# A change to a kernel

A Trainium2 kernel in Tile. Each change is traced through the code before it is run; then its result is given, and at the end why.

## The inputs

From the reference program:

~~~python
kernel_name = 'mk_adj_resnorm_d2_adj_64_d89787'
def setup_inputs(seed: int = 0):
    np.random.seed(seed)
    _w = jnp.asarray
    def _rec_inputs():
        import jax
        import jax.numpy as jnp
        _gk = jax.random.key(seed)
        x = -0.0002928 + 1 * jax.random.normal(jax.random.fold_in(_gk, 1), (8, 2048, 64), jnp.float32)
        _a = jax.random.bernoulli(jax.random.fold_in(_gk, 2), 0.00195312, (2048, 2048))
        _a = jnp.logical_or(_a, jnp.swapaxes(_a, -1, -2))
        _a = jnp.logical_or(_a, jnp.eye(2048, dtype=bool))
        _af = _a.astype(jnp.float32)
        _af = _af / jnp.maximum(_af.sum(-1, keepdims=True), 1.0)
        adj = _af
        return x, adj
    x, adj = _rec_inputs()
    def _L0_gnn_setup():
        import jax, jax.numpy as jnp
        import numpy as np
        key = jax.random.key(seed)
        ks = jax.random.split(key, 5)
        B, N, IN, OUT, K, D = (32, 2048, 64, 64, 3, 16)
        x = jax.random.normal(ks[0], (B, N, IN), dtype=jnp.float32)
        A = jax.random.uniform(ks[1], (N, N), dtype=jnp.float32)
        A = A / jnp.sum(A, axis=-1, keepdims=True)
        embedding = jax.random.normal(ks[2], (N, D), dtype=jnp.float32) * 0.3
        weight = jax.random.normal(ks[3], (D, K, IN, OUT), dtype=jnp.float32) * 0.1
        bias = jax.random.normal(ks[4], (D, OUT), dtype=jnp.float32) * 0.1
        return {'x': x, 'A': A, 'embedding': embedding, 'weight': weight, 'bias': bias}
    _L0_gnn_all = _L0_gnn_setup()
    _L0_gnn_in = {k: v for k, v in _L0_gnn_all.items() if k in ('embedding', 'weight', 'bias', )}
    del _L0_gnn_all
    def _L1_gnn_setup():
        import jax, jax.numpy as jnp
        import numpy as np
        B, N, IN_SIZE, K, OUT = (32, 2048, 64, 2, 64)
        NUM_MATRICES = 2 * K + 1
        key = jax.random.key(seed)
        k1, k2, k3, k4 = jax.random.split(key, 4)
        inputs_and_state = jax.random.normal(k1, (B, N, IN_SIZE), dtype=jnp.float32)
        support0 = jax.random.uniform(k2, (N, N), dtype=jnp.float32) / N
        support1 = jax.random.uniform(k3, (N, N), dtype=jnp.float32) / N
        fan_in, fan_out = (IN_SIZE * NUM_MATRICES, OUT)
        std = 1.414 * np.sqrt(2.0 / (fan_in + fan_out))
        weight = jax.random.normal(k4, (fan_in, fan_out), dtype=jnp.float32) * std
        bias = jnp.zeros((OUT,), dtype=jnp.float32)
        return {'inputs_and_state': inputs_and_state, 'support0': support0, 'support1': support1, 'weight': weight, 'bias': bias}
    _L1_gnn_all = _L1_gnn_setup()
    _L1_gnn_in = {k: v for k, v in _L1_gnn_all.items() if k in ('weight', 'bias', )}
    del _L1_gnn_all
    return {
        "x": x,
        "adj": adj,
        "L0_gnn_embedding": _L0_gnn_in["embedding"],
        "L0_gnn_weight": _L0_gnn_in["weight"],
        "L0_gnn_bias": _L0_gnn_in["bias"],
        "L1_gnn_weight": _L1_gnn_in["weight"],
        "L1_gnn_bias": _L1_gnn_in["bias"],
    }
~~~

## The kernel

This version passes the check below. Parts that the changes do not touch are left out, as marked.

~~~python
from contextlib import ExitStack
import concourse.bass as bass
import concourse.tile as tile
from concourse import mybir
from concourse.masks import make_identity
from concourse._compat import with_exitstack
F32 = mybir.dt.float32
F32R = mybir.dt.float32r
I32 = mybir.dt.int32
AF = mybir.ActivationFunctionType
ALU = mybir.AluOpType
AX = mybir.AxisListType
PSUM = bass.MemoryType.PSUM
P = 128
B, N, C = 8, 2048, 64
NT = N // P
D = 16
# ... lines 18 to 24 stand in the diff
def rows(adj, t):
    h, j = divmod(t, NT // 2)
    return adj[h, :, :, j * P : (j + 1) * P].rearrange("k m n -> m k n")
@with_exitstack
def pattern(
    ctx: ExitStack,
    tc: tile.TileContext,
    x: bass.AP,
    xT: bass.AP,
    adj: bass.AP,
    diag: bass.AP,
    rcols: bass.AP,
    bias: bass.AP,
    pack: bass.AP,
    w0: bass.AP,
    out: bass.AP,
    flag: bass.AP,
):
    nc = tc.nc
    def pool(stack, name, bufs, **kw):
        return stack.enter_context(tc.tile_pool(name=name, bufs=bufs, **kw))
    keep = pool(ctx, "fkeep", 1)
    work = pool(ctx, "fwork", 2)
# ... lines 48 to 56 stand in the diff
    work2 = pool(layer0, "fwork2", 2)
    def bank(name):
        return psum.tile([P, 2, 512], F32, tag="ps", name=name)
    z0 = [z0pool.tile([P, B * C], F32, tag=f"z0_{k}", name=f"z0_{k}") for k in range(NT)]
    z1 = keep.tile([P, NT, B * C], F32, tag="z1", name="z1")
    z2 = keep.tile([P, NT, B * C], F32, tag="z2", name="z2")
    z = [z0, [z1[:, t, :] for t in range(NT)], [z2[:, t, :] for t in range(NT)]]
    def bc(s, t):
# ... lines 65 to 75 stand in the diff
    ebias = const.tile([P, NT, C], F32, tag="ebias", name="ebias")
    w = [const.tile([P, D, C], F32, tag=f"w{k}", name=f"w{k}") for k in range(3)]
    v = const.tile([P, 3, C], F32, tag="v", name="v")
# ... lines 79 to 88 stand in the diff
        nc.vector.memset(idle, 0.0)
        for _ in range(WARM):
            nc.tensor.matmul(pb[0][:, 0, :], lhsT=idle[:, :P], rhs=idle[:, P:], start=True, stop=True)
        nc.vector.memset(eps, EPS)
        nc.vector.memset(part, 1.0 / C)
        make_identity(nc, ident)
        for j in range(4):
            for g in range(4):
                q = slice(32 * g, 32 * g + D)
                nc.tensor.matmul(
                    pb[g // 2][:, g % 2, j * C : (j + 1) * C], lhsT=eT[q, j * P : (j + 1) * P], rhs=b0_sb[q],
                    start=True, stop=True, tile_position=(32 * g, 0),
                )
        for h in range(2):
# ... lines 103 to 183 stand in the diff
                nc.tensor.transpose(pt[:, h, j * C : (j + 1) * C], src[q, 2 * j * C : 2 * (j + 1) * C], ident[q, q])
        tt = work2.tile([P, B // 2, P], F32, tag=tag, name=tag)
        nc.scalar.copy(
            tt.rearrange("p j (h n) -> p h j n", h=2), pt[:, :, : B // 2 * C].rearrange("p h (j n) -> p h j n", n=C)
        )
        return tt
    def wide(c):
        return c.unsqueeze(2).to_broadcast([P, B, C])
    def rsqrt(ss):
        def col(name):
            return work.tile(list(ss.shape), F32, tag=f"{name}{ss.shape[1]}", name=name)
        va = col("ln_v")
        nc.vector.scalar_tensor_tensor(va, ss, 1.0 / C, eps.to_broadcast(list(ss.shape)), ALU.mult, ALU.add)
        sd = col("ln_sd")
        nc.scalar.activation(sd, ss, AF.Sqrt, bias=eps, scale=1.0 / C)
        r0 = col("ln_r0")
        nc.vector.reciprocal(r0, sd)
        q = col("ln_q")
        nc.vector.scalar_tensor_tensor(q, r0, -0.5, r0, ALU.mult, ALU.mult)
        nc.vector.tensor_tensor(q, q, va, ALU.mult)
        r = col("ln_r")
        nc.vector.scalar_tensor_tensor(r, q, 1.5, r0, ALU.add, ALU.mult)
        return r
    def square_sums(src, to):
        sq = work.tile([P, B, C], F32, tag="ln_sq", name="sq")
        nc.scalar.activation(sq, src, AF.Square)
        nc.vector.tensor_reduce(to, sq, AX.X, ALU.add)
    def layernorm(src):
        s = work.tile([P, B], F32, tag="ln_s", name="s")
        nc.vector.tensor_reduce(s, src, AX.X, ALU.add)
        nc.vector.tensor_tensor(s, s, part, ALU.mult)
        xc = xcpool.tile([P, B, C], F32, tag="ln_xc", name="xc")
        nc.gpsimd.tensor_tensor(xc, src, wide(s), ALU.subtract)
        ss = work.tile([P, B], F32, tag="ln_ss", name="ss")
        square_sums(xc, ss)
        nc.gpsimd.tensor_tensor(xc, xc, wide(rsqrt(ss)), ALU.mult)
        return xc
    def store(t, r):
        got = xcpool.tile([P, B, C], F32, tag="ln_xc", name="got")
        nc.gpsimd.tensor_tensor(got, bc(2, t), wide(r), ALU.mult)
        nc.scalar.dma_start(out=out[t], in_=got)
    def mix0(t, tt, between):
        acc = work.tile([P, B, C], F32, tag="acc", name="acc")
        for g in range(2):
            part = acc[:, 4 * g : 4 * g + 4, :]
            nc.gpsimd.tensor_tensor(
                part.rearrange("p (j i) c -> p j i c", j=2),
                bc(0, t)[:, 4 * g : 4 * g + 4, :].rearrange("p (i j) c -> p j i c", j=2),
# ... lines 232 to 238 stand in the diff
                for i in range(2):
                    for k in range(3):
                        for j in range(2):
                            q = slice(j * C, (j + 1) * C)
                            nc.tensor.matmul(
                                pm[:, j, i], lhsT=tt[k][q, 2 * g + i, :], rhs=w[k][q, ds, :],
                                start=(k == 0), stop=(k == 2),
                            )
                for d in range(DG):
                    dd = dg * DG + d
                    nc.vector.scalar_tensor_tensor(
# ... lines 250 to 258 stand in the diff
                    nc.tensor.matmul(
                        pm[:, j, i * 3 * C : (i + 1) * 3 * C], lhsT=hT[q, 2 * g + i, :], rhs=v[q],
                        start=True, stop=True,
                    )
            got = pm[:, :, : 6 * C].rearrange("p j (i k c) -> p j i k c", i=2, k=3)
            bs = slice(4 * g, 4 * g + 4)
            for s in range(2):
                nc.scalar.copy(bc(s, t)[:, bs, :].rearrange("p (i j) c -> p j i c", j=2), got[:, :, :, 2 - s, :])
            nc.vector.tensor_tensor(
                bc(2, t)[:, bs, :].rearrange("p (i j) c -> p j i c", j=2), got[:, :, :, 0, :],
# ... lines 269 to 362 stand in the diff
            if t + 1 < NT:
                done["tt"] = operands(t + 1)
        new = t, mix0(t, tt, between)
        tt = done.get("tt")
# ... lines 367 to 375 stand in the diff
        return c
    def check():
        zeros = work.tile([P, NT], F32, tag="zeros", name="zeros")
        nc.vector.tensor_scalar(zeros, rcol, 0.0, None, ALU.is_equal)
        bad = work.tile([P, 1], F32, tag="bad", name="bad")
        nc.vector.tensor_tensor(bad, count("n_nz", nonzero), count("n_eq", equal), ALU.not_equal)
        nc.vector.tensor_add(bad, bad, count("n_0", zeros))
        ones = work.tile([P, 1], F32, tag="ones", name="ones")
        nc.vector.memset(ones, 1.0)
# ... lines 385 to 417 stand in the diff
            for i in range(8):
                k = 8 * c + i
                add_block([a], s[:, i, :], hls[k], k == 0, k == NT - 1)
# ... lines 421 to 427 stand in the diff
            if t == 11:
                late_values["scales"] = rsqrt(sums.rearrange("p t b -> p (t b)"))
# ... lines 430 to 442 stand in the diff
@with_exitstack
def general(
    ctx: ExitStack,
    tc: tile.TileContext,
    x: bass.AP,
    adj: bass.AP,
    bias: bass.AP,
    pack: bass.AP,
    w0: bass.AP,
    out: bass.AP,
):
    nc = tc.nc
    const = ctx.enter_context(tc.tile_pool(name="const", bufs=1))
    zpool = ctx.enter_context(tc.tile_pool(name="z", bufs=1))
    work = ctx.enter_context(tc.tile_pool(name="work", bufs=2))
    apool = ctx.enter_context(tc.tile_pool(name="adj", bufs=SLOTS))
    ps_hop = ctx.enter_context(tc.tile_pool(name="ps_hop", bufs=2, space=PSUM))
    ps_tp = ctx.enter_context(tc.tile_pool(name="ps_tp", bufs=2, space=PSUM))
    ps_mix = ctx.enter_context(tc.tile_pool(name="ps_mix", bufs=2, space=PSUM))
    z = [zpool.tile([P, 2, B, C], F32, tag=f"z{t}", name=f"z{t}") for t in range(NT)]
    ident = const.tile([P, P], F32, tag="ident", name="ident")
    make_identity(nc, ident)
    emb_sb = const.tile([P, NT, D], F32, tag="emb", name="emb_sb")
    ebias = const.tile([P, NT, C], F32, tag="ebias", name="ebias")
    w = [const.tile([P, D, C], F32, tag=f"w{k}", name=f"w{k}") for k in range(3)]
    v = const.tile([P, 3, C], F32, tag="v", name="v")
    bias1 = const.tile([P, C], F32, tag="bias1", name="bias1")
    def load_constants():
        nc.gpsimd.dma_start(out=emb_sb, in_=pack[:, : NT * D].rearrange("p (t d) -> p t d", d=D))
        b0_sb = work.tile([D, C], F32, tag="ln_xc", name="b0_sb")
        nc.gpsimd.dma_start(out=b0_sb, in_=bias[0:D, N // 4 :])
        for g in range(4):
            eT = work.tile([D, N // 4], F32, tag="acc", name=f"eT{g}")
            nc.gpsimd.dma_start(out=eT, in_=bias[32 * g : 32 * g + D, : N // 4])
# ... lines 477 to 482 left out
        wl = work.tile([P, 5, C], F32, tag="ln_sq", name="wl")
        nc.gpsimd.dma_start(
            out=wl, in_=pack[:, NT * D + C :].rearrange("p (k o) -> p k o", k=5)
        )
        w24 = work.tile([P, C], F32, tag="x2", name="w24")
        nc.vector.tensor_add(w24, wl[:, 2, :], wl[:, 4, :])
        nc.vector.tensor_sub(v[:, 0, :], wl[:, 0, :], w24)
        for h in range(2):
            q = slice(h * C, (h + 1) * C)
            nc.vector.tensor_add(v[q, 0, :], v[q, 0, :], ident[q, q])
        nc.vector.tensor_add(v[:, 1, :], wl[:, 1, :], wl[:, 3, :])
        nc.vector.tensor_scalar_mul(v[:, 2, :], w24, 2.0)
        nc.gpsimd.dma_start(out=bias1, in_=pack[:, NT * D : NT * D + C])
    blocks = {}
    def load_block(t, tag):
        a = apool.tile([P, NT, P], F32, tag="a", name=f"a{t}_{tag}")
        nc.sync.dma_start(out=a, in_=rows(adj, t))
# ... lines 500 to 505 left out
    def hop(t, src, ks):
        ph = ps_hop.tile([P, B, C], F32, tag="hop", name="ph")
        for j, k in enumerate(ks):
            nc.tensor.matmul(ph, lhsT=blocks[t][:, k, :], rhs=src(k), start=(j == 0), stop=(j == NT - 1))
        return ph
    def first_sums(slabs):
        accs = [ps_hop.tile([P, B, C], F32, tag="hop", name="ph") for _ in range(2)]
        accs += [ps_tp.tile([P, B, C], F32, tag="tp", name="pt") for _ in range(2)]
        for _ in range(2):
            pm = ps_mix.tile([P, 2, B, C], F32, tag="mix", name="pm")
            accs += [pm[:, 0], pm[:, 1]]
        for k in range(NT):
            for t in range(FIRST):
                nc.tensor.matmul(
                    accs[t], lhsT=slabs[k][:, t, :], rhs=z[k][:, 0], start=(k == 0), stop=(k == NT - 1)
                )
        for t in range(FIRST):
            nc.scalar.copy(z[t][:, 1], accs[t])
    def transpose(src, tag):
        tt = work.tile([P, B // 2, P], F32, tag=tag, name=tag)
        pt = ps_tp.tile([P, B // 2, P], F32, tag="tp", name="pt")
        for j in range(B // 2):
            nc.tensor.transpose(pt[:, j, :], src[:, 2 * j : 2 * j + 2, :], ident)
        nc.scalar.copy(tt, pt)
        return tt
    def layernorm(src):
        def col(name):
            return work.tile([P, B], F32, tag=name, name=name)
        def wide(c):
            return c.unsqueeze(2).to_broadcast([P, B, C])
        s = col("ln_s")
        nc.vector.tensor_reduce(s, src, AX.X, ALU.add)
        nm = col("ln_nm")
        nc.vector.tensor_scalar_mul(nm, s, -1.0 / C)
        xc = work.tile([P, B, C], F32, tag="ln_xc", name="xc")
        nc.gpsimd.tensor_tensor(xc, src, wide(nm), ALU.add)
        sq = work.tile([P, B, C], F32, tag="ln_sq", name="sq")
        nc.scalar.activation(sq, xc, AF.Square)
        ss = col("ln_ss")
        nc.vector.tensor_reduce(ss, sq, AX.X, ALU.add)
        va = col("ln_v")
        nc.vector.tensor_scalar(va, ss, 1.0 / C, EPS, ALU.mult, ALU.add)
# ... lines 548 to 554 left out
        nc.vector.tensor_scalar(q, q, -0.5, 1.5, ALU.mult, ALU.add)
        r = col("ln_r")
        nc.vector.tensor_mul(r, r0, q)
        nc.gpsimd.tensor_tensor(xc, xc, wide(r), ALU.mult)
        return xc
    def mix0(t, tt):
        acc = work.tile([P, B, C], F32, tag="acc", name="acc")
        for g in range(2):
            part = acc[:, 4 * g : 4 * g + 4, :]
            nc.gpsimd.tensor_tensor(
                part.rearrange("p (j i) c -> p j i c", j=2),
                z[t][:, 0, 4 * g : 4 * g + 4, :].rearrange("p (i j) c -> p j i c", j=2),
                ebias[:, t : t + 1, :].unsqueeze(1).to_broadcast([P, 2, 2, C]), ALU.add,
            )
            for dg in range(D // DG):
                ds = slice(dg * DG, (dg + 1) * DG)
                pm = ps_mix.tile([P, 2, 2, DG, C], F32, tag="mix", name="pm")
                for i in range(2):
                    for k in range(3):
                        for j in range(2):
                            q = slice(j * C, (j + 1) * C)
                            nc.tensor.matmul(
                                pm[:, j, i], lhsT=tt[k][q, 2 * g + i, :], rhs=w[k][q, ds, :],
# ... lines 578 to 585 left out
    def project(t, h, u):
        hT = transpose(h, "hT")
        for g in range(2):
            pm = ps_mix.tile([P, 2, 512], F32, tag="mix", name="pu")
            for i in range(2):
                for j in range(2):
                    q = slice(j * C, (j + 1) * C)
                    nc.tensor.matmul(
                        pm[:, j, i * 3 * C : (i + 1) * 3 * C], lhsT=hT[q, 2 * g + i, :], rhs=v[q],
                        start=True, stop=True,
                    )
            got = pm[:, :, : 6 * C].rearrange("p j (i k c) -> p j i k c", i=2, k=3)
            bs = slice(4 * g, 4 * g + 4)
            for k in range(2):
                nc.scalar.copy(u[t][:, k, bs, :].rearrange("p (i j) c -> p j i c", j=2), got[:, :, :, 2 - k, :])
            nc.vector.tensor_tensor(
                z[t][:, 0, bs, :].rearrange("p (i j) c -> p j i c", j=2), got[:, :, :, 0, :],
                bias1.unsqueeze(1).unsqueeze(1).to_broadcast([P, 2, 2, C]), ALU.add,
            )
    ks = list(range(NT))
    with tc.tile_pool(name="slab", bufs=1) as spool:
        slabs = []
        for k in range(NT):
            nc.scalar.dma_start(out=z[k][:, 0], in_=x[k])
            slabs.append(spool.tile([P, FIRST, P], F32, tag=f"s{k}", name=f"s{k}"))
# ... lines 611 to 623 left out
    ks = order
    order = next_order(order)
    behind = mixed = None
    for i, t in enumerate(order):
# ... lines 628 to 636 left out
        if behind is not None:
            mixed = bt, mix0(bt, tt)
# ... lines 639 to 643 left out
    ks = order
# ... lines 645 to 649 left out
    ks = order
    order = next_order(order)
    for i, t in enumerate(order):
        ph = hop(t, lambda k: z[k][:, 1], ks)
        acc = work.tile([P, B, C], F32, tag="acc", name="acc")
# ... lines 655 to 657 left out
def gnn_kernel(tc, x, xT, adj, diag, rcols, bias, pack, w0, out):
    nc = tc.nc
    with tc.tile_pool(name="flag", bufs=1) as fpool:
        flag = fpool.tile([1, 1], I32, tag="flag", name="flag")
        odd = pattern(tc, x, xT, adj, diag, rcols, bias, pack, w0, out, flag)
        with tc.If(odd > 0):
            general(tc, x, adj, bias, pack, w0, out)
def kernel(x, adj, L0_gnn_embedding, L0_gnn_weight, L0_gnn_bias, L1_gnn_weight, L1_gnn_bias):
# ... lines 666 to 670 left out
    def spread(a):
        to = _np.zeros((4, 32, a.shape[2]), a.dtype)
# ... lines 673 to 676 left out
    x, adj, emb = _np.asarray(x), _np.asarray(adj), _np.asarray(L0_gnn_embedding)
# ... lines 678 to 697 left out
    args = [nc.dram_tensor(k, a.shape, mybir.dt.from_np(a.dtype), kind="ExternalInput").ap() for k, a in arrays.items()]
    args.append(nc.dram_tensor("out_0", (NT, P, B, C), F32, kind="ExternalOutput").ap())
# ... lines 700 to 702 left out
    got = r.results[0]["out_0"]
    got = got.reshape(NT, P, 2, 2, 2, C).transpose(2, 4, 3, 0, 1, 5)
    return lay(got.reshape(B, N, C))
~~~

## The check

Each version is built for the chip and then run in the instruction-level simulator with its race detector on. The run must end, and the outputs must be finite and agree with the reference within bounds. A version can fail by a data race, a semaphore race, a deadlock, NaN or inf, wrong values, a read of memory that it has not written, or a refusal by the build. The simulator fills memory that was never written with NaN and refuses most reads of bytes that still belong to an earlier tile. Tile gives a tile its slot at its first write; tiles of one tag take their slots in the order in which the code first writes them, while other ready work may be reordered; a deadlock over slots is found when the kernel is built.

## Change 1, to the kernel above

~~~diff
--- before.py
+++ after.py
@@ -18,7 +18,7 @@
 DG = 4
 EPS = 1e-5
 FIRST = 8
-HL = 3
+HL = 8
 RAW = 6
 WARM = 7
 SLOTS = 3
@@ -48,9 +48,11 @@
     xcpool = pool(ctx, "fxc", 4)
     rawp = pool(ctx, "fraw", RAW)
     spool = pool(ctx, "fs", 4)
+    rowpool = pool(ctx, "frow", 1, side="right")
+    scratch = pool(ctx, "fdram", 1, space=bass.MemoryType.DRAM)
     psum = pool(ctx, "fps", 4, space=PSUM)
     hops = ctx.enter_context(ExitStack())
-    hpool = pool(hops, "fhl", HL, side="right")
+    hpool = pool(ctx, "fhl", HL, side="right")
     z0pool = pool(hops, "fz0", 1, side="right")
     layer0 = ctx.enter_context(ExitStack())
     const = pool(layer0, "fconst", 1)
@@ -65,11 +67,11 @@
         return z[s][t].rearrange("p (b c) -> p b c", c=C)
     rcol = keep.tile([P, NT], F32, tag="rcol", name="rcol")
     equal = keep.tile([P, 2 * NT], F32, tag="equal", name="equal")
-    nonzero = keep.tile([P, 3 * NT], F32, tag="nonzero", name="nonzero")
+    nonzero = keep.tile([P, 2 * NT], F32, tag="nonzero", name="nonzero")
     eps = keep.tile([P, 1], F32, tag="eps", name="eps")
     part = keep.tile([P, B], F32, tag="part", name="part")
-    rrow = const.tile([P, N], F32, tag="rrow", name="rrow")
-    ident = const.tile([P, P], F32, tag="ident", name="ident")
+    rrow = rowpool.tile([P, N], F32, tag="rrow", name="rrow")
+    ident = keep.tile([P, P], F32, tag="ident", name="ident")
     pack_sb = const.tile([P, NT * D + C], F32, tag="pack", name="pack_sb")
     emb_sb = pack_sb[:, : NT * D].rearrange("p (t d) -> p t d", d=D)
     bias1 = pack_sb[:, NT * D :]
@@ -79,10 +81,15 @@
     def load(q, to, src):
         return tc.keep_in_program_order(q.dma_start(out=to, in_=src))
     late_copies = []
+    in_order = []
+    def ordered(ins):
+        if in_order:
+            tc.keep_in_program_order(ins)
     def first_constants():
         load(nc.scalar, z[0][0], x[0].rearrange("n b c -> n (b c)"))
         bias_sb = rawp.tile([P, N // 4 + C], F32, tag="raw", name="bias_sb")
         load(nc.scalar, bias_sb, bias)
+        load(nc.scalar, rcol, rcols)
         eT, b0_sb = bias_sb[:, : N // 4], bias_sb[:, N // 4 :]
         pb = [bank("pb") for _ in range(2)]
         idle = spool.tile([P, 5 * P], mybir.dt.bfloat16, tag="s", name="idle")
@@ -103,81 +110,81 @@
             to = ebias[:, 8 * h : 8 * h + 8, :].rearrange("p (g t) c -> p g (t c)", g=2)
             late_copies.append((to, pb[h][:, :, : 4 * C]))
     wl = work2.tile([P, 5, C], F32, tag="t0", name="wl")
-    loads = [(rcol, rcols), (pack_sb, pack[:, : NT * D + C])]
-    loads += [(wl.rearrange("p k o -> p (k o)"), pack[:, NT * D + C :]), (rrow, diag.to_broadcast([P, N]))]
+    loads = [(pack_sb, pack[:, : NT * D + C]), (wl.rearrange("p k o -> p (k o)"), pack[:, NT * D + C :])]
     loads += [(w[k].rearrange("p d o -> p (d o)"), w0[k]) for k in range(3)]
+    loads += [(rrow, diag.to_broadcast([P, N]))]
     def work_out_weights():
-        nc.vector.tensor_sub(w[0], w[0], w[2])
-        nc.vector.tensor_scalar_mul(w[2], w[2], 2.0)
+        ordered(nc.vector.tensor_sub(w[0], w[0], w[2]))
+        ordered(nc.vector.tensor_scalar_mul(w[2], w[2], 2.0))
         w24 = work2.tile([P, C], F32, tag="w24", name="w24")
-        nc.vector.tensor_add(w24, wl[:, 2, :], wl[:, 4, :])
-        nc.vector.tensor_sub(v[:, 0, :], wl[:, 0, :], w24)
+        ordered(nc.vector.tensor_add(w24, wl[:, 2, :], wl[:, 4, :]))
+        ordered(nc.vector.tensor_sub(v[:, 0, :], wl[:, 0, :], w24))
         for h in range(2):
             q = slice(h * C, (h + 1) * C)
-            nc.vector.tensor_add(v[q, 0, :], v[q, 0, :], ident[q, q])
-        nc.vector.tensor_add(v[:, 1, :], wl[:, 1, :], wl[:, 3, :])
-        nc.vector.tensor_scalar_mul(v[:, 2, :], w24, 2.0)
+            ordered(nc.vector.tensor_add(v[q, 0, :], v[q, 0, :], ident[q, q]))
+        ordered(nc.vector.tensor_add(v[:, 1, :], wl[:, 1, :], wl[:, 3, :]))
+        ordered(nc.vector.tensor_scalar_mul(v[:, 2, :], w24, 2.0))
         mean = work2.tile([P, 4], F32, tag="mean", name="mean")
-        nc.vector.tensor_reduce(mean[:, :3], v, AX.X, ALU.add)
-        nc.vector.tensor_reduce(mean[:, 3:], bias1, AX.X, ALU.add)
-        nc.vector.tensor_scalar_mul(mean, mean, 1.0 / C)
-        nc.vector.tensor_tensor(v, v, mean[:, :3].unsqueeze(2).to_broadcast([P, 3, C]), ALU.subtract)
-        nc.vector.tensor_tensor(bias1, bias1, mean[:, 3:].to_broadcast([P, C]), ALU.subtract)
-    in_order = []
-    def vector(ins):
-        if in_order:
-            tc.keep_in_program_order(ins)
-    def load_slab(k, n0, width):
-        raw = rawp.tile([P, width], F32, tag="raw", name="raw")
+        ordered(nc.vector.tensor_reduce(mean[:, :3], v, AX.X, ALU.add))
+        ordered(nc.vector.tensor_reduce(mean[:, 3:], bias1, AX.X, ALU.add))
+        ordered(nc.vector.tensor_scalar_mul(mean, mean, 1.0 / C))
+        ordered(nc.vector.tensor_tensor(v, v, mean[:, :3].unsqueeze(2).to_broadcast([P, 3, C]), ALU.subtract))
+        ordered(nc.vector.tensor_tensor(bias1, bias1, mean[:, 3:].to_broadcast([P, C]), ALU.subtract))
+    def load_slab(src, shape):
+        raw = rawp.tile(shape, F32, tag="raw", name="raw")
+        load(nc.sync, raw, src)
+        return raw
+    def slab(k, n0, width):
         h, j = divmod(n0, N // 2)
-        tc.keep_in_program_order(nc.sync.dma_start(out=raw, in_=adj[h, k, :, j : j + width]))
-        return raw
+        return load_slab(adj[h, k, :, j : j + width], [P, width])
     def places(raw):
         s = spool.tile(list(raw.shape), F32R, tag="s", name="s")
-        vector(nc.vector.tensor_scalar(s, raw, 0.0, None, ALU.not_equal))
+        ordered(nc.vector.tensor_scalar(s, raw, 0.0, None, ALU.not_equal))
         return s
-    def places_equal(raw, n0, count):
-        s = spool.tile(list(raw.shape), F32R, tag="s", name="s")
-        nc.vector.scalar_tensor_tensor(
-            s, raw, 0.0, rrow[:, n0 : n0 + raw.shape[1]], ALU.add, ALU.is_equal, accum_out=count
+    def test(k, h):
+        raw = slab(k, h * HALF, HALF)
+        r, count = rrow[:, h * HALF : (h + 1) * HALF], equal[:, h * NT + k : h * NT + k + 1]
+        return lambda: ordered(
+            nc.vector.scalar_tensor_tensor(raw, raw, 0.0, r, ALU.add, ALU.is_equal, accum_out=count)
         )
-        return s
-    def places_counted(raw, count):
-        s = spool.tile(list(raw.shape), F32R, tag="s", name="s")
-        nc.vector.tensor_scalar(s, raw, 0.0, 0.0, ALU.not_equal, ALU.add, accum_out=count)
-        return s
-    def halves(src, pool=hpool, tag="hl"):
-        hl = pool.tile([P, 2, B * C], F32R, tag=tag, name="hl")
-        nc.scalar.copy(hl[:, 0], src)
-        vector(nc.vector.tensor_tensor(hl[:, 1], src, hl[:, 0], ALU.subtract))
-        return hl
+    def halves(src, to):
+        ordered(nc.scalar.copy(to[0], src))
+        ordered(nc.vector.tensor_tensor(to[1], src, to[0], ALU.subtract))
+        return to
     def add_block(accs, s, hl, first, last):
         for i, a in enumerate(accs):
             for h in range(2):
                 nc.tensor.matmul(
-                    a, lhsT=s[:, i * P : (i + 1) * P], rhs=hl[:, h],
+                    a, lhsT=s[:, i * P : (i + 1) * P], rhs=hl[h],
                     start=(first and h == 0), stop=(last and h == 1),
                 )
-    def run(steps, ahead=2):
-        got = {}
-        for i in range(-ahead, len(steps)):
-            if i + ahead < len(steps):
-                got[i + ahead] = steps[i + ahead][0]()
+    todo = []
+    def run(steps, ahead=2, far=4):
+        features, got = {}, {}
+        for i in range(-far, len(steps)):
+            if i + far < len(steps):
+                features[i + far] = steps[i + far][0]()
+            if 0 <= i + ahead < len(steps):
+                got[i + ahead] = steps[i + ahead][1]()
             if i >= 0:
-                steps[i][1](*got.pop(i))
+                steps[i][2](got.pop(i), features.pop(i))
+                for _ in range(2):
+                    if todo:
+                        todo.pop(0)()
                 yield
     def banks(n):
         pairs = [bank("acc") for _ in range(n // 2)]
         return [p[:, i] for p in pairs for i in range(2)]
-    def evict(s, t, a, on_act):
+    def evict(to, t, a, on_act):
+        r = rcol[:, t : t + 1]
         if on_act:
-            got = work.tile([P, B * C], F32, tag="acc", name="got")
-            nc.scalar.activation(got, a, AF.Copy, scale=rcol[:, t : t + 1])
-            nc.gpsimd.tensor_tensor(z[s][t], z[s][t], got, ALU.add)
+            got = work.tile(list(a.shape), F32, tag="acc", name="got")
+            ordered(nc.scalar.activation(got, a, AF.Copy, scale=r))
+            ordered(nc.gpsimd.tensor_tensor(to, to, got, ALU.add))
         else:
-            nc.vector.scalar_tensor_tensor(z[s][t], a, rcol[:, t : t + 1], z[s][t], ALU.mult, ALU.add)
-    def transpose(src, tag):
-        pt = bank("pt")
+            ordered(nc.vector.scalar_tensor_tensor(to, a, r, to, ALU.mult, ALU.add))
+    def transpose(src, tag, pt=None):
+        pt = bank("pt") if pt is None else pt
         for j in range(B // 2):
             for h in range(2):
                 q = slice(h * C, (h + 1) * C)
@@ -232,7 +239,7 @@
                 ebias[:, t : t + 1, :].unsqueeze(1).to_broadcast([P, 2, 2, C]), ALU.add,
             )
             for dg in range(D // DG):
-                if g == 1 and dg == 2:
+                if g == 1 and dg == D // DG - 1:
                     between()
                 ds = slice(dg * DG, (dg + 1) * DG)
                 pm = bank("pm").rearrange("p j (i d c) -> p j i d c", i=2, d=DG)
@@ -250,9 +257,9 @@
                         part, pm[:, :, :, d, :].rearrange("p j i c -> p (j i) c"), emb_sb[:, t, dd : dd + 1], part, ALU.mult, ALU.add
                     )
         return layernorm(acc)
-    def project(t, hT):
+    def project(t, hT, pus=None):
         for g in range(2):
-            pm = bank("pu")
+            pm = bank("pu") if pus is None else pus[g]
             for i in range(2):
                 for j in range(2):
                     q = slice(j * C, (j + 1) * C)
@@ -269,94 +276,198 @@
                 bias1.unsqueeze(1).unsqueeze(1).to_broadcast([P, 2, 2, C]), ALU.add,
             )
     HALF = N // 2
+    Q = N // 4
+    BC = B * C // 2
+    KK = NT // 2
     first_constants()
-    def hop_x(g, k):
+    sums_of = scratch.tile([KK, 2, P, 4, Q], F32, tag="sums", name="sums_of")
+    S1, S2, S4, S3 = range(4)
+    couple = []
+    def put_together(g, kk):
+        x0, x1 = couple
+        couple.clear()
+        to = z2[:, 4 * (kk % 4) : 4 * (kk % 4) + 4, :]
+        for i, (a, b, op) in enumerate((
+            (x0[:, 1], x1[:, 1], ALU.add), (to[:, S1], x0[:, 0], ALU.subtract),
+            (x1[:, 0], to[:, S2], ALU.subtract), (x0[:, 0], x0[:, 1], ALU.subtract),
+        )):
+            ordered(nc.vector.tensor_tensor(to[:, i], a, b, op))
+        ordered(nc.gpsimd.dma_start(out=sums_of[kk, g], in_=to))
+    def hop_x(g, kk, j):
+        k = kk + KK * j
+        def features():
+            if g == 0 and k > 0:
+                load(nc.sync, z[0][k], x[k].rearrange("n b c -> n (b c)"))
         def operands():
+            hl = [hpool.tile([P, B * C], F32R, tag="hl", name="hl") for _ in range(2)]
             if g == 0 and k == 0:
-                raws = [load_slab(0, j * HALF // 2, HALF // 2) for j in range(2)]
-                hl = halves(z[0][0])
-                in_order.append(True)
-                ss = [places(raw) for raw in raws]
+                s = spool.tile([P, 2, Q], F32R, tag="s", name="s")
+                raws = [load_slab(adj[h, 0, :, :Q], [P, Q]) for h in range(2)]
+                halves(z[0][0], hl)
+                for h in range(2):
+                    ordered(nc.vector.tensor_scalar(s[:, h], raws[h], 0.0, None, ALU.not_equal))
                 for to, src in late_copies:
-                    vector(nc.vector.tensor_copy(to, src))
-                in_order.clear()
-                return ss, hl
-            if g == 0:
-                load(nc.sync, z[0][k], x[k].rearrange("n b c -> n (b c)"))
-            raw = load_slab(k, g * HALF, HALF)
-            if (g or k >= 8) and loads:
-                load(nc.sync, *loads.pop(0))
-            return [places(raw)], halves(z[0][k])
-        def use(ss, hl):
-            if k == 0:
+                    ordered(nc.vector.tensor_copy(to, src))
+                return s, hl
+            raw = load_slab(adj[:, k, :, g * Q : (g + 1) * Q].rearrange("h m n -> m h n"), [P, 2, Q])
+            return places(raw), halves(z[0][k], hl)
+        def use(got, _):
+            s, hl = got
+            if kk == 0 and j == 0:
                 accs[:] = banks(8)
-            n = 8 // len(ss)
-            for j, s in enumerate(ss):
-                add_block(accs[n * j : n * (j + 1)], s, hl, k == 0, k == NT - 1)
-            if k == NT - 1:
+            last = kk == KK - 1 and j == 1
+            add_block(accs, s.rearrange("p h n -> p (h n)"), hl, kk == 0 and j == 0, last)
+            if last:
                 for i, a in enumerate(accs):
-                    t = 8 * g + i
+                    t = 4 * g + i if i < 4 else 4 * g + i + 4
                     if i % 2:
-                        nc.vector.tensor_scalar_mul(z[1][t], a, rcol[:, t : t + 1])
+                        ordered(nc.vector.tensor_scalar_mul(z[1][t], a, rcol[:, t : t + 1]))
                     else:
-                        nc.scalar.activation(z[1][t], a, AF.Copy, scale=rcol[:, t : t + 1])
-                if g == 1:
+                        ordered(nc.scalar.activation(z[1][t], a, AF.Copy, scale=rcol[:, t : t + 1]))
+            seen = work.tile([P, 2, Q], mybir.dt.bfloat16, tag="ln_sq", name="seen")
+            i = g * NT + k
+            ordered(nc.scalar.activation(seen, s, AF.Copy, accum_out=nonzero[:, i : i + 1]))
+            couple.append(s)
+            if j == 1:
+                put_together(g, kk)
+        return features, operands, use
+    M1, M6, M7, M5, M3, M2, M4 = PRODUCTS = (
+        ((0, 0), "B11", None), (S2, "T2", None), (S3, "T3", None), (S1, "T1", (1, 1)),
+        (S4, "B22", (0, 1)), ((0, 1), "B21", (0, 0)), ((1, 1), "T4", (1, 0)),
+    )
+    def seven_products(s, to, done, first=None):
+        sums, kept = [], {}
+        def sum_of_y(kk, name):
+            def quarter(half, b):
+                return z[s][kk + KK * (half - 1)][:, (b - 1) * BC : b * BC]
+            def add(to, a, b, op):
+                ordered(nc.vector.tensor_tensor(to, a, b, op))
+                return to
+            if name[0] == "B":
+                return quarter(int(name[1]), int(name[2]))
+            if name == "T2":
+                if kk % 2 == 0:
+                    tag = "acc" if kk < KK // 2 else "ln_sq"
+                    kept[kk // 2] = work.tile([P, 2, BC], F32, tag=tag, name="t2")
+                y = kept[kk // 2][:, kk % 2]
+                return add(y, add(y, quarter(2, 2), quarter(1, 2), ALU.subtract), quarter(1, 1), ALU.add)
+            y = xcpool.tile([P, BC], F32, tag="ln_xc", name="y")
+            if name == "T4":
+                return add(y, kept[kk // 2][:, kk % 2], quarter(2, 1), ALU.subtract)
+            a, b = (quarter(1, 2), quarter(1, 1)) if name == "T1" else (quarter(2, 2), quarter(1, 2))
+            return add(y, a, b, ALU.subtract)
+        def step(p, kk):
+            which, name, finished = PRODUCTS[p]
+            def features():
+                if first is not None and (p, kk) == (1, 2):
+                    first(*sums[1])
+                hl = hpool.tile([P, 2, BC], F32R, tag="hl", name="hl")
+                return halves(sum_of_y(kk, name), [hl[:, 0], hl[:, 1]])
+            def operands():
+                if isinstance(which, tuple):
+                    S = places(slab(kk + KK * which[1], which[0] * HALF, HALF))
+                else:
+                    S = spool.tile([P, 2, Q], F32, tag="s", name="s")
+                    load(nc.sync, S, sums_of[kk, :, :, which, :].rearrange("g m n -> m g n"))
+                    S = S.rearrange("p g n -> p (g n)").bitcast(F32R)
+                if s == 1 and loads:
+                    load(nc.sync, *loads.pop(0))
+                return S
+            def use(S, hl):
+                if p == 0 and kk == 0:
+                    sums.extend([bank("accT") for _ in range(2)] for _ in range(2))
+                acc = sums[p % 2]
+                for i in range(2):
+                    for h in range(2):
+                        for c in range(2):
+                            nc.tensor.matmul(
+                                acc[i][:, c], lhsT=hl[h][:, i * P : (i + 1) * P], rhs=S[:, c * 512 : (c + 1) * 512],
+                                start=(kk == 0 and h == 0), stop=(kk == KK - 1 and h == 1),
+                            )
+                if kk < KK - 1:
+                    return
+                for i in range(2):
+                    for c in range(2):
+                        todo.append(lambda i=i, c=c: put(acc[i][:, c], i, c))
+                while p == 6 and todo:
+                    todo.pop(0)()
+                if finished is not None:
+                    todo.extend([lambda: None, lambda: None])
+                    done(*finished, acc)
+                if s == 1 and p == 4:
                     work_out_weights()
-        return operands, use
-    def hop_z1(g, k):
-        def operands():
-            i = g * NT + k
-            return places_equal(load_slab(k, g * HALF, HALF), g * HALF, equal[:, i : i + 1]), halves(z[1][k])
-        def use(s, hl):
-            if k == 0:
-                accs[:] = [bank("accT") for _ in range(B // 2)]
-            for i in range(B // 2):
-                for h in range(2):
-                    for c in range(2):
-                        nc.tensor.matmul(
-                            accs[i][:, c], lhsT=hl[:, h, i * P : (i + 1) * P], rhs=s[:, c * 512 : (c + 1) * 512],
-                            start=(k == 0 and h == 0), stop=(k == NT - 1 and h == 1),
-                        )
-            if k == NT - 1:
-                for i in range(B // 2):
-                    for c in range(2):
-                        n0, t0 = g * HALF + c * 512, 8 * g + 4 * c
-                        to = z2[:, t0 : t0 + 4, i * P : (i + 1) * P]
-                        r = rrow[:, n0 : n0 + 512].rearrange("p (t n) -> p t n", n=P)
-                        got = accs[i][:, c].rearrange("p (t n) -> p t n", n=P)
-                        if c == 0:
-                            nc.vector.tensor_tensor(to, got, r, ALU.mult)
-                        else:
-                            nc.scalar.copy(to, got)
-                            nc.gpsimd.tensor_tensor(to, to, r, ALU.mult)
-        return operands, use
+            def put(src, i, c):
+                src = src.rearrange("p (t n) -> p t n", n=P)
+                def add(where, first, op=ALU.add):
+                    ordered(nc.vector.tensor_tensor(to(*where, i, c), to(*first, i, c), src, op))
+                product = PRODUCTS[p]
+                if product is M1:
+                    ordered(nc.scalar.copy(to(0, 0, i, c), src))
+                elif product is M6:
+                    add((0, 1), (0, 0))
+                elif product is M7:
+                    add((1, 0), (0, 1))
+                elif product is M5:
+                    add((1, 1), (1, 0))
+                    add((0, 1), (0, 1))
+                else:
+                    add(finished, finished, ALU.subtract if product is M4 else ALU.add)
+            return features, operands, use
+        return [step(p, kk) for p in range(7) for kk in range(KK)]
+    def to_z2(a, b, i, c):
+        return z2[:, 8 * a + 4 * c : 8 * a + 4 * c + 4, (2 * b + i) * P : (2 * b + i + 1) * P]
+    def times_r(a, b, i, c):
+        n0 = a * HALF + c * 512
+        r = rrow[:, n0 : n0 + 512].rearrange("p (t n) -> p t n", n=P)
+        ordered(nc.gpsimd.tensor_tensor(to_z2(a, b, i, c), to_z2(a, b, i, c), r, ALU.mult))
+    def done_z2(a, b, acc):
+        for c in range(2):
+            for i in range(2):
+                todo.append(lambda i=i, c=c: times_r(a, b, i, c))
     accs = []
-    for _ in run([hop(g, k) for hop in (hop_x, hop_z1) for g in range(2) for k in range(NT)]):
+    in_order.append(True)
+    steps = [hop_x(g, kk, j) for g in range(2) for kk in range(KK) for j in range(2)]
+    for _ in run(steps + seven_products(1, to_z2, done_z2)):
         pass
+    while todo:
+        todo.pop(0)()
+    in_order.clear()
+    for _ in range(2):
+        bank("skip")
     def operands(t):
         xt = work2.tile([P, B // 2, P], F32, tag="t0", name="xt")
         nc.gpsimd.dma_start(out=xt, in_=xT[t])
         return [xt, transpose(z[1][t], "t1"), z[2][t].rearrange("p (j n) -> p j n", n=P)]
-    def hop_h(g, first, n, k):
-        def operands():
-            if g == 0 and k == NT - 1:
-                project(mixed[0], transpose(mixed[1].rearrange("p b c -> p (b c)"), "hT"))
-                layer0.close()
-            i = g * NT + k
-            return places_counted(load_slab(k, first * P, n * P), nonzero[:, i : i + 1]), halves(z[0][k])
-        def use(s, hl):
-            if k == 0:
-                accs[:] = banks(n)
-            add_block(accs, s, hl, k == 0, k == NT - 1)
-            if k == NT - 1:
-                for i, a in enumerate(accs):
-                    evict(1, first + i, a, i % 2)
-        return operands, use
-    third = run([hop_h(g, first, n, k) for g, (first, n) in enumerate(((0, 4), (8, 8), (4, 4))) for k in range(NT)])
+    zT, tpool = {}, ExitStack()
+    def first_of_h(x0, x1):
+        project(mixed[0], transpose(mixed[1].rearrange("p b c -> p (b c)"), "hT", x0), (x1, x0))
+        layer0.close()
+        in_order.append(True)
+        t_pool = pool(tpool, "fzT", 1, reuse_waits="tile")
+        for a in range(2):
+            for c in range(2):
+                zT[a, c] = t_pool.tile([P, 4, B * C], F32, tag=f"zT{a}{c}", name="zT")
+    def to_zT(a, b, i, c):
+        return zT[a, c][:, :, (2 * b + i) * P : (2 * b + i + 1) * P]
+    def done_zT(a, b, acc):
+        def back(i, c):
+            bank = acc[i][:, c].rearrange("p (u n) -> p u n", u=2)
+            for u in range(2):
+                t = 4 * i + 2 * c + u
+                for j in range(2):
+                    src = zT[a, t // 4][:, t % 4, (2 * b + j) * P : (2 * b + j + 1) * P]
+                    nc.tensor.transpose(bank[:, u, j * P : (j + 1) * P], src, ident)
+            for u in range(2):
+                t = 8 * a + 4 * i + 2 * c + u
+                evict(z[1][t][:, b * BC : (b + 1) * BC], t, bank[:, u], c)
+        for i in range(2):
+            for c in range(2):
+                todo.append(lambda i=i, c=c: back(i, c))
     mixed = None
     tt = operands(0)
     for t in range(NT):
         done = {}
+        test(t // 2, t % 2)()
         def between():
             if mixed is not None:
                 done["hT"] = transpose(mixed[1].rearrange("p b c -> p (b c)"), "hT")
@@ -367,9 +478,6 @@
         if mixed is not None:
             project(mixed[0], done["hT"])
         mixed = new
-    for _ in third:
-        pass
-    hops.close()
     def count(name, src):
         c = work.tile([P, 1], F32, tag=name, name=name)
         nc.vector.tensor_reduce(c, src, AX.X, ALU.add)
@@ -385,33 +493,68 @@
         pf = bank("pf")
         nc.tensor.matmul(pf[0:1, 0, 0:1], lhsT=bad, rhs=ones, start=True, stop=True)
         nc.vector.tensor_scalar(flag, pf[0:1, 0, 0:1], 0.0, None, ALU.is_gt)
+    def load_flag():
         loaded, (odd,) = nc.values_load_multi_w_load_instructions(flag[0:1, 0:1], min_val=0, max_val=1)
         for load in loaded:
             behind.enter_context(tc.issue_after(load.ins))
         return odd
-    late = pool(ctx, "flate", 1, reuse_waits="tile")
-    ks = [0, 1, 2, 3, 8, 9, 10, 11, 12, 13, 14, 15, 4, 5, 6, 7]
+    EARLY = 8
+    late = []
+    ks = list(range(NT))
     hls = {}
     sums = keep.tile([P, 8, B], F32, tag="sums", name="sums")
     late_values = {}
     def hop_g(k):
+        tests = []
+        def features():
+            if k == 0:
+                hops.close()
+            if k == EARLY:
+                tpool.close()
+            if k in (0, EARLY):
+                side = dict(side="right") if k == 0 else {}
+                late.append(pool(ctx, f"flate{k}", 1, reuse_waits="tile", **side))
+            hl = late[-1].tile([P, 2, B * C], F32R, tag=f"hl{k}", name="hl")
+            hls[k] = halves(z[1][k], [hl[:, 0], hl[:, 1]])
+            return hls[k]
         def operands():
-            hls[k] = halves(z[1][k], late, f"hl{k}")
-            return places(load_slab(k, 0, HALF)), hls[k]
+            s = places(slab(k, 0, HALF))
+            if k > 0:
+                tests.append(test(KK + (k - 1) // 2, (k - 1) % 2))
+            if k == NT - 1:
+                tests.append(test(NT - 1, 1))
+            return s
         def use(s, hl):
-            if k == ks[0]:
-                accs[:] = banks(8)
-            add_block(accs, s, hl, k == ks[0], k == ks[-1])
-            if k == ks[-1]:
+            if k == 0:
+                bank("skip"), bank("skip")
+                accs[:] = banks(4)
+                add_block(accs, s, hl, True, False)
+                waiting.append((s[:, 4 * P :], hl, True, False))
+                return
+            add_block(accs[:4], s, hl, False, k == NT - 1)
+            if k == 1:
+                while todo:
+                    todo.pop(0)()
+                accs.extend(banks(4))
+                add_block(accs[4:], *waiting.pop())
+            add_block(accs[4:], s[:, 4 * P :], hl, False, k == NT - 1)
+            todo.extend(tests)
+            if k == NT - 1:
                 for t, a in enumerate(accs):
-                    evict(2, t, a, t % 2)
-        return operands, use
+                    evict(z[2][t], t, a, t % 2)
+                while todo:
+                    todo.pop(0)()
+        return features, operands, use
+    waiting = []
     def hop_tile(t, c):
         def operands():
+            in_order.clear()
             raw = rawp.tile([P, 8, P], F32, tag="raw", name="raw")
             tc.keep_in_program_order(nc.sync.dma_start(out=raw, in_=rows(adj, t)[:, 8 * c : 8 * c + 8, :]))
-            return (places(raw),)
-        def use(s):
+            return places(raw)
+        def features():
+            pass
+        def use(s, _):
             if c == 0:
                 late_values["acc"] = bank("a")[:, 0]
             a = late_values["acc"]
@@ -421,7 +564,9 @@
             if c == 0:
                 return
             if t == 9:
-                late_values["odd"] = check()
+                check()
+            if t == 10:
+                late_values["odd"] = load_flag()
             for o in (2 * t - 16, 2 * t - 15):
                 if o < 8:
                     square_sums(bc(2, o), sums[:, o, :])
@@ -430,13 +575,14 @@
             if t >= 12:
                 for o in (2 * t - 24, 2 * t - 23):
                     store(o, late_values["scales"][:, o * B : (o + 1) * B])
-            evict(2, t, a, False)
+            evict(z[2][t], t, a, False)
             ss = work.tile([P, B], F32, tag="ln_ss", name="ss")
             square_sums(bc(2, t), ss)
             store(t, rsqrt(ss))
-        return operands, use
+        return features, operands, use
     behind = ExitStack()
-    for _ in run([hop_g(k) for k in ks] + [hop_tile(t, c) for t in range(8, NT) for c in range(2)]):
+    third = seven_products(0, to_zT, done_zT, first_of_h)
+    for _ in run(third + [hop_g(k) for k in ks] + [hop_tile(t, c) for t in range(8, NT) for c in range(2)]):
         pass
     behind.close()
     return late_values["odd"]
~~~

### Trace

1. Diff in order.
- `HL = 8`; new `frow` (right side) and DRAM `fdram`; `fhl` moves to `ctx`.
- `nonzero` shrinks; `rrow` goes to `frow`, `ident` to `keep`.
- `ordered` wraps instructions; `rcol` loads early; the load list is reordered.
- `test` counts equality in place in `raw`; `halves` writes given views.
- `run` gains features four steps ahead and pops two `todo` entries per step; `evict` takes a target.
- `transpose` and `project` accept given PSUM tiles.
- `hop_x` works on column quarters and `put_together` stages sums in `z2`, then DRAM.
- `seven_products` replaces both `hop_z1` and `hop_h`; `zT` pool; `hop_g` and the late pools are re-timed; the flag load is split from `check`.

2. Is the algebra right? With x0, x1 the two halves of m, the stored rows are S1=A21+A22, S2=S1-A11, S4=A12-S2, S3=A11-A21, matching `S1, S2, S4, S3 = range(4)`. T1=B12-B11, T2=B22-B12+B11, T3=B22-B12, T4=T2-B21. The puts give 00=M1, 01=M1+M6, 10=01+M7, 11=10+M5, 01+=M5, then 01+=M3, 00+=M2, 10-=M4. That is a consistent seven-product scheme, so values are not the suspicion.

3. Staging shapes: `to` is `[P,4,512]` and `sums_of[kk, g]` is `[P,4,512]`. The read `sums_of[kk, :, :, which, :]` becomes `[P,2,512]`. Both sides are tiles, so the DRAM read follows the write and a reused `z2` stage waits for its DMA. The `F32` tile viewed by `.bitcast(F32R)` holds small integers; the Trainium skill does not say how a builder treats that view.

4. Features reaching ahead of results. `hop_x` has steps 0 to 31. The feature of step 35 (z1[3]) is issued at i=31; z1[0..3] were written at step 15. Step 36 (z1[4]) is issued at i=32, after `use` of step 31 wrote z1[4..7]. Sound.

5. PSUM: `sums` takes four two-bank tiles, all 8 banks. One matmul covers 512 fp32, one bank, as the Trainium skill requires. `first_of_h` uses `sums[1]` at i=6, before product p=1 first accumulates at step 8. Its transpose and projection groups finish before M6 starts with `start=True`. No overlap is left.

6. Lifetimes at the end of `third` (56 steps). `hops.close()` is in the feature of `hop_g` k=0, emitted at i=52. The last T4 feature, step 55, is emitted at i=51, so z0 has been read by then in program order. Backs for (0,0): product 5 ends at step 47; two puts pop there, two at 48, two empty entries at 49, backs at 50 and 51. z1[0] is therefore final before its halves at i=52.

7. Space, in bytes per partition, first layer: keep 66688, work 11648, xc 8192, raw 24576, s 16384, row 8192, hl 16384, z0 32768, const 18432, work2 12864, flag 32: 216160. After `layer0.close()`, 31296 are exchanged for 32768 of `zT`: 217632. The Trainium skill puts usable space at about 208 KiB, 212992 bytes, so this sum is above that figure; the old sum, 212128, was below it. Tags first used late (the 64-column rsqrt tiles, counts, `sums`) account for 3264 of it. Whether the builder charges them here, and the exact limit, are not printed. This stays an open danger of a refusal.

8. Which tags does T2 hold? `tag = "acc" if kk < KK // 2 else "ln_sq"`: kk=0 and kk=2 each create a `[P, 2, BC]` tile in `acc`, kk=4 and kk=6 in `ln_sq`. `work` has `bufs` 2, so kept[0] and kept[1] fill both `acc` slots. Their last readers are T4's features, `add(y, kept[kk // 2][:, kk % 2], ...)`, product 6, steps 48 to 51.

9. Does anything else write a new `acc` tile between? In the s=1 pass `done_z2` only multiplies in place, and mix0's `acc` tiles come after that pass's T4. Closed for s=1.

10. In the s=0 pass `done_zT` queues `back(i, c)`, which calls `evict(..., c)`. For c=1 this runs `got = work.tile(list(a.shape), F32, tag="acc", name="got")` and `nc.scalar.activation(got, ...)`. Timing: product 3 finishes (1,1) at step 31. Its puts pop at 31 and 32, empty entries at 33, back(0,0) and back(0,1) at 34. At i=34 features have reached step 38, product 4, kk=6. T4 of step 48 is emitted at i=44, and kept[0] is last read by step 49's feature at i=45.

11. Can the scheduler run T4 early and free the slot? T4's y uses `ln_xc` (4 slots) and needs only kept and z0, so data would allow it. But `first_of_h` did `in_order.append(True)`, and only `hop_tile` clears it. So the ACT write of `got` is kept in order ahead of later `nc.scalar.copy(to[0], src)` of step 39 onward. The Vector subtraction of step 39 needs that copy, and T4's Vector instruction for step 48 is kept behind that subtraction.

12. The chain is: `got` waits for kept[0]'s release; the release waits for T4 at steps 48 and 49; T4 waits on Vector behind the halves of step 39; those wait on ACT behind `got`. No line breaks this cycle. The other `acc` slot is held by `kept[1]`, which T4 reads only at steps 50 and 51, so `got` has no other slot.

13. Remaining places. `kept` in `ln_sq` has no competing user before T4 in this pass: `square_sums` comes only in `hop_tile`. Equality tests write `raw` in place with their own release. The skip banks are never written and never read.

14. Weighing: the slot cycle on `acc` arises on every schedule that respects program order, and is found while building. The space sum could instead bring a refusal, but rests on a limit known only approximately. The forecast is a deadlock over the `acc` slots, with refusal for space as the second possibility.

Verdict before the run: it deadlocks (chance of passing: 13 in 100).

### Result

The version was refused by the build.

~~~text
ValueError: Not enough space for pool "fwork2" with 12.5625 kb per partition, max_allocated=0 in MemoryType.SB. There was 9.3125 kb per partition left
  Pool allocated at kernel.py:45
  line 847, in kernel: gnn_kernel(tc, *args)
  line 806, in gnn_kernel: with tc.tile_pool(name="flag", bufs=1) as fpool:
~~~

## Trying a fix

Step 7 found it: "fwork2" wants 12.5625 kb, 9.3125 kb remain, so 3.25 kb is missing, and `zT` later needs 4800 bytes. `HL = 8` set it off; five slots cover the live `hl` tiles. The second edit breaks the `acc` cycle of steps 10 to 12.

~~~diff
--- before.py
+++ after.py
@@ -19,5 +19,5 @@
 EPS = 1e-5
 FIRST = 8
-HL = 8
+HL = 5
 RAW = 6
 WARM = 7
@@ -460,5 +460,5 @@
             for u in range(2):
                 t = 8 * a + 4 * i + 2 * c + u
-                evict(z[1][t][:, b * BC : (b + 1) * BC], t, bank[:, u], c)
+                evict(z[1][t][:, b * BC : (b + 1) * BC], t, bank[:, u], False)
         for i in range(2):
             for c in range(2):
~~~

Three slots fewer free 6144 bytes: the totals become 210016 and 211488, below the 212832 that the message implies. In `hop_x` the sixth live tile waits only for an earlier step's matmuls, whose operands are already emitted; the seven products need five. `back` no longer writes `acc` while T2 holds both slots. The builder's view of `.bitcast(F32R)` and an unseen ordering fault remain the risks. Chance of passing: 64 in 100.

The patched version passed the check.

The run confirms that the pools now fit and that the build finds no deadlock; the patched version was not run on a chip. The patch cures the space. "needs 4800 bytes" is wrong: 4800 is the shortfall, `zT` takes 32768. "five slots cover" holds within the products; `hop_x` keeps six tiles live, and eight are live at the handover to the products, so later tiles wait there for earlier matmuls. The `acc` edit, which moves all of `back`'s evictions to Vector, was not tested alone.

## Why change 1 failed

The rule: a pool reserves, for each tag, its largest tile times `bufs`, and the pools that are live together must fit. Step 7 quotes about 208 KiB usable, and the message implies 212832 bytes. The kernel before the change stayed inside at 212128 bytes: its `fhl` held 3 tiles of 4096 bytes, 12288 in all. The change made that 8 of 2048, or 16384; `rrow` and `ident` only move between pools, which adds nothing at the peak that was refused. They now outlive `layer0.close()`, though, and together with the new `zT` tiles that makes the second peak.

On a chip. The build refuses this version, so no program exists and nothing reaches a chip.

The trace in hindsight. Step 7 added up the right bytes, 216160 and 217632, both above the limit it quoted, then left the result as "an open danger of a refusal". It doubted whether late tags are charged. Its own numbers made that doubt idle at the second peak: without the 3264 bytes of late tags, the `zT` peak is still 214368. The step also had a calibration in hand, 212128 for the passing kernel.

Step 14 then ranked a slot cycle above a sum that exceeds the memory on every schedule. The refusal for space came first; it names `fwork2` and no slots.

The cycle of steps 8 to 12 over `acc` was never run by itself. The printed order of `kept`, `got` and the ordered halves supports it for the quarters (1,1) and (0,1), so a second fault is likely but not shown. The patched version does not have it: `back` passes `False` to `evict`, so no `got` waits there for `kept` to be released. The evictions at the end of `hop_g` still use `acc`, but T4 has read `kept` by then.

To carry over. When a change adds a pool or alters a pool's slot count, tile sizes or lifetime, sum every pool live together, each tag's largest tile times `bufs`, at each peak. Compare that with the sum of the passing kernel and about 208 KiB, and rank a sum over the limit as a refusal.
